# Key/value projection maps split between the prologue and the first six attention trips, with new PSUM banks, load order and norm-statistics schedule

A Trainium2 kernel in raw Bass, reviewed for correctness before it was run.

## The reference

~~~python
import numpy as np
import jax
import jax.numpy as jnp
def _softmax(x, axis=-1):
    return jax.nn.softmax(x, axis=axis)
def _gelu(x):
    return jax.nn.gelu(x, approximate=True)
def _silu(x):
    return jax.nn.silu(x)
def _sigmoid(x):
    return jax.nn.sigmoid(x)
def _layernorm(x, axis=-1, eps=1e-05):
    m = jnp.mean(x, axis=axis, keepdims=True)
    v = jnp.var(x, axis=axis, keepdims=True)
    return (x - m) / jnp.sqrt(v + eps)
def _scatter_add(tgt, idx, src, axis=0):
    return tgt.at[idx].add(src)
def _segment_sum(src, seg, n):
    return jax.ops.segment_sum(src, seg, n)
kernel_name = 'mk_flamingo_gated_d1_seqx_r4_0a0707'
def setup_inputs(seed: int=0):
    np.random.seed(seed)
    _w = jnp.asarray
    def _rec_inputs():
        import jax
        import jax.numpy as jnp
        _rk = jax.random.key(seed)
        x = 7.22e-05 + 1 * jax.random.normal(jax.random.fold_in(_rk, 1), (4, 1024, 256), jnp.float32)
        _lenS = 1024 - jax.random.randint(jax.random.fold_in(_rk, 7), (4,), 0, max(1, 1024 // 4) + 1, jnp.int32)
        _lenS2 = 154 - jax.random.randint(jax.random.fold_in(_rk, 8), (4,), 0, max(1, 154 // 4) + 1, jnp.int32)
        _ctx_768P = jax.random.normal(jax.random.fold_in(_rk, 11), (4, 16, 192), jnp.float32)
        _ctx_768c = jax.random.dirichlet(jax.random.fold_in(_rk, 511), 0.3 * jnp.ones((16,), jnp.float32), (4, 154))
        _ctx_768t = jnp.einsum('bsk,bkd->bsd', _ctx_768c, _ctx_768P)
        _ctx_768t = _ctx_768t * jax.lax.rsqrt(jnp.mean(jnp.square(_ctx_768t)) + 1e-12) * 0.953939
        ctx_768 = -0.000191848 + 0.999787 * (_ctx_768t + 0.3 * jax.random.normal(jax.random.fold_in(_rk, 611), (4, 154, 192), jnp.float32))
        _validS = jnp.arange(1024)[None, :] < _lenS[:, None]
        _validS2 = jnp.arange(154)[None, :] < _lenS2[:, None]
        _causal = jnp.tril(jnp.ones((1024, 1024), dtype=bool))
        mask_BxS2_bk0 = jnp.logical_not(jnp.broadcast_to(_validS2[:, :], (4, 154)))
        _g = jax.random.normal(jax.random.fold_in(_rk, 9001), (2, 1), jnp.float32)
        _g = jnp.sign(_g) * jnp.maximum(jnp.abs(_g), 1.0) + (_g == 0) * 1.0
        g_xattn = _g[0]
        g_ffn = _g[1]
        return (x, ctx_768, mask_BxS2_bk0, g_xattn, g_ffn)
    x, ctx_768, mask_BxS2_bk0, g_xattn, g_ffn = _rec_inputs()
    def _L0_xattn_setup():
        import jax, jax.numpy as jnp
        import numpy as np
        HEADS = 8
        DIM_HEAD = 64
        QUERY_DIM = 256
        CONTEXT_DIM = 192
        INNER = HEADS * DIM_HEAD
        key = jax.random.key(seed)
        ks = jax.random.split(key, 8)
        b, n, j = (4, 512, 512)
        x = jax.random.normal(ks[0], (b, n, QUERY_DIM), dtype=jnp.float32)
        context = jax.random.normal(ks[1], (b, j, CONTEXT_DIM), dtype=jnp.float32)
        mask = jax.random.randint(ks[2], (b, j), 0, 2).astype(jnp.bool_)
        W_q = jax.random.normal(ks[3], (QUERY_DIM, INNER), dtype=jnp.float32) / np.sqrt(QUERY_DIM)
        W_k = jax.random.normal(ks[4], (CONTEXT_DIM, INNER), dtype=jnp.float32) / np.sqrt(CONTEXT_DIM)
        W_v = jax.random.normal(ks[5], (CONTEXT_DIM, INNER), dtype=jnp.float32) / np.sqrt(CONTEXT_DIM)
        W_o = jax.random.normal(ks[6], (INNER, QUERY_DIM), dtype=jnp.float32) / np.sqrt(INNER)
        b_o = jax.random.normal(ks[7], (QUERY_DIM,), dtype=jnp.float32) * 0.01
        return {'x': x, 'context': context, 'mask': mask, 'W_q': W_q, 'W_k': W_k, 'W_v': W_v, 'W_o': W_o, 'b_o': b_o}
    _L0_xattn_all = _L0_xattn_setup()
    _L0_xattn_in = {k: v for k, v in _L0_xattn_all.items() if k in ('W_q', 'W_k', 'W_v', 'W_o', 'b_o')}
    del _L0_xattn_all
    def _L0_ffn_setup():
        import jax, jax.numpy as jnp
        import numpy as np
        HIDDEN = 256
        MOE_INTER = 128
        SHARED_INTER = 512
        N_EXPERTS = 32
        TOP_K = 6
        N_GROUP = 8
        TOPK_GROUP = 4
        ROUTED_SCALE = 2.5
        def _relu2(x):
            return jnp.square(jax.nn.relu(x))
        def _router(x, gate_w, e_bias):
            T = x.shape[0]
            logits = x.astype(jnp.float32) @ gate_w.astype(jnp.float32).T
            scores = jax.nn.sigmoid(logits)
            sc = scores + e_bias[None, :]
            g = sc.reshape(T, N_GROUP, N_EXPERTS // N_GROUP)
            group_scores = jax.lax.top_k(g, 2)[0].sum(-1)
            group_idx = jax.lax.top_k(group_scores, TOPK_GROUP)[1]
            group_mask = jnp.zeros_like(group_scores).at[jnp.arange(T)[:, None], group_idx].set(1.0)
            score_mask = jnp.repeat(group_mask, N_EXPERTS // N_GROUP, axis=1)
            masked = jnp.where(score_mask > 0, sc, 0.0)
            topk_idx = jax.lax.stop_gradient(jax.lax.top_k(masked, TOP_K)[1])
            topk_w = jnp.take_along_axis(scores, topk_idx, axis=1)
            topk_w = topk_w / (topk_w.sum(-1, keepdims=True) + 1e-20)
            topk_w = topk_w * ROUTED_SCALE
            return (topk_idx, topk_w)
        if __name__ == '__main__':
            out = reference(**setup_inputs())
            print(out.shape, out.dtype)
        key = jax.random.key(seed)
        ks = jax.random.split(key, 6)
        s = 0.02
        return {'hidden_states': jax.random.normal(ks[0], (2, 256, HIDDEN), jnp.float32), 'gate_w': jax.random.normal(ks[1], (N_EXPERTS, HIDDEN), jnp.float32) * s, 'e_bias': jnp.zeros((N_EXPERTS,), jnp.float32), 'up_w': jax.random.normal(ks[2], (N_EXPERTS, MOE_INTER, HIDDEN), jnp.float32) * s, 'down_w': jax.random.normal(ks[3], (N_EXPERTS, HIDDEN, MOE_INTER), jnp.float32) * s, 'shared_up_w': jax.random.normal(ks[4], (SHARED_INTER, HIDDEN), jnp.float32) * s, 'shared_down_w': jax.random.normal(ks[5], (HIDDEN, SHARED_INTER), jnp.float32) * s}
    _L0_ffn_all = _L0_ffn_setup()
    _L0_ffn_in = {k: v for k, v in _L0_ffn_all.items() if k in ('gate_w', 'e_bias', 'up_w', 'down_w', 'shared_up_w', 'shared_down_w')}
    del _L0_ffn_all
    return {'x': x, 'ctx_768': ctx_768, 'mask_BxS2_bk0': mask_BxS2_bk0, 'g_xattn': g_xattn, 'g_ffn': g_ffn, 'L0_xattn_W_q': _L0_xattn_in['W_q'], 'L0_xattn_W_k': _L0_xattn_in['W_k'], 'L0_xattn_W_v': _L0_xattn_in['W_v'], 'L0_xattn_W_o': _L0_xattn_in['W_o'], 'L0_xattn_b_o': _L0_xattn_in['b_o'], 'L0_ffn_gate_w': _L0_ffn_in['gate_w'], 'L0_ffn_e_bias': _L0_ffn_in['e_bias'], 'L0_ffn_up_w': _L0_ffn_in['up_w'], 'L0_ffn_down_w': _L0_ffn_in['down_w'], 'L0_ffn_shared_up_w': _L0_ffn_in['shared_up_w'], 'L0_ffn_shared_down_w': _L0_ffn_in['shared_down_w']}
def reference(x, ctx_768, mask_BxS2_bk0, g_xattn, g_ffn, L0_xattn_W_q, L0_xattn_W_k, L0_xattn_W_v, L0_xattn_W_o, L0_xattn_b_o, L0_ffn_gate_w, L0_ffn_e_bias, L0_ffn_up_w, L0_ffn_down_w, L0_ffn_shared_up_w, L0_ffn_shared_down_w):
    import jax
    import jax.numpy as jnp
    def _L0_xattn_ref(x, context, mask, W_q, W_k, W_v, W_o, b_o):
        import jax, jax.numpy as jnp
        import numpy as np
        HEADS = 8
        DIM_HEAD = 64
        QUERY_DIM = 256
        CONTEXT_DIM = 192
        INNER = HEADS * DIM_HEAD
        b, n, _ = x.shape
        j = context.shape[1]
        scale = DIM_HEAD ** (-0.5)
        q = (x @ W_q).reshape(b, n, HEADS, DIM_HEAD)
        k = (context @ W_k).reshape(b, j, HEADS, DIM_HEAD)
        v = (context @ W_v).reshape(b, j, HEADS, DIM_HEAD)
        sim = jnp.einsum('bihd,bjhd->bhij', q, k) * scale
        max_neg = -jnp.finfo(sim.dtype).max
        sim = jnp.where(mask[:, None, None, :], sim, max_neg)
        attn = jax.nn.softmax(sim, axis=-1)
        out = jnp.einsum('bhij,bjhd->bihd', attn, v).reshape(b, n, INNER)
        return out @ W_o + b_o
    def _L0_ffn_ref(hidden_states, gate_w, e_bias, up_w, down_w, shared_up_w, shared_down_w):
        import jax, jax.numpy as jnp
        import numpy as np
        HIDDEN = 256
        MOE_INTER = 128
        SHARED_INTER = 512
        N_EXPERTS = 32
        TOP_K = 6
        N_GROUP = 8
        TOPK_GROUP = 4
        ROUTED_SCALE = 2.5
        def _relu2(x):
            return jnp.square(jax.nn.relu(x))
        def _router(x, gate_w, e_bias):
            T = x.shape[0]
            logits = x.astype(jnp.float32) @ gate_w.astype(jnp.float32).T
            scores = jax.nn.sigmoid(logits)
            sc = scores + e_bias[None, :]
            g = sc.reshape(T, N_GROUP, N_EXPERTS // N_GROUP)
            group_scores = jax.lax.top_k(g, 2)[0].sum(-1)
            group_idx = jax.lax.top_k(group_scores, TOPK_GROUP)[1]
            group_mask = jnp.zeros_like(group_scores).at[jnp.arange(T)[:, None], group_idx].set(1.0)
            score_mask = jnp.repeat(group_mask, N_EXPERTS // N_GROUP, axis=1)
            masked = jnp.where(score_mask > 0, sc, 0.0)
            topk_idx = jax.lax.stop_gradient(jax.lax.top_k(masked, TOP_K)[1])
            topk_w = jnp.take_along_axis(scores, topk_idx, axis=1)
            topk_w = topk_w / (topk_w.sum(-1, keepdims=True) + 1e-20)
            topk_w = topk_w * ROUTED_SCALE
            return (topk_idx, topk_w)
        if __name__ == '__main__':
            out = reference(**setup_inputs())
            print(out.shape, out.dtype)
        B, S, H = hidden_states.shape
        x = hidden_states.reshape(-1, H)
        T = x.shape[0]
        topk_idx, topk_w = _router(x, gate_w, e_bias)
        combine = jnp.zeros((T, N_EXPERTS), topk_w.dtype).at[jnp.arange(T)[:, None], topk_idx].add(topk_w)
        h = _relu2(jnp.einsum('th,eih->tei', x, up_w))
        h = h * combine[:, :, None]
        moe_out = jnp.einsum('tei,ehi->th', h, down_w)
        shared = _relu2(x @ shared_up_w.T) @ shared_down_w.T
        return (moe_out + shared).reshape(B, S, H)
    x = x + jnp.tanh(g_xattn[0]) * _L0_xattn_ref(_layernorm(x, axis=-1), ctx_768, mask_BxS2_bk0, L0_xattn_W_q, L0_xattn_W_k, L0_xattn_W_v, L0_xattn_W_o, L0_xattn_b_o)
    x = x + jnp.tanh(g_ffn[0]) * _L0_ffn_ref(_layernorm(x, axis=-1), L0_ffn_gate_w, L0_ffn_e_bias, L0_ffn_up_w, L0_ffn_down_w, L0_ffn_shared_up_w, L0_ffn_shared_down_w)
    return x
_drawn_inputs = setup_inputs
def setup_inputs(seed=0):
    import zlib
    import numpy as np
    out = dict(_drawn_inputs(seed))
    spreads = {'L0_ffn_e_bias': (0.0, 0.374)}
    factors = {'L0_xattn_b_o': 8.0, 'L0_ffn_gate_w': 3.297, 'L0_ffn_up_w': 2.71}
    for name, (base, spread) in spreads.items():
        noise = np.random.default_rng([zlib.crc32(name.encode()), seed]).standard_normal(out[name].shape)
        drawn = base * np.exp(spread * noise) if base else spread * noise
        out[name] = jnp.asarray(drawn.astype(out[name].dtype))
    for name, factor in factors.items():
        out[name] = (out[name] * factor).astype(out[name].dtype)
    return out
~~~

## The kernel before

This version passed the check below.

Parts that the change does not touch are left out, as marked.

~~~python
from contextlib import ExitStack
import concourse.bass as bass
from concourse import mybir
F32 = mybir.dt.float32
BF16 = mybir.dt.bfloat16
I32 = mybir.dt.int32
U32 = mybir.dt.uint32
U8 = mybir.dt.uint8
ALU = mybir.AluOpType
ACT = mybir.ActivationFunctionType
AX_X = mybir.AxisListType.X
P = 128
EPS = 1e-5
BIG = 3.0e38
MASKED = 2.0 ** 100
RSQRT_MAGIC = 1597463007.0
ROUTED_SCALE = 2.5
N_TOK, D = 4096, 256
NB, J = 4, 154
NH, DH, INNER = 8, 64, 512
KC, MC = D // P, INNER // P
NE, NG, GE, TOPG, TOPK = 32, 8, 4, 4, 6
NT = N_TOK // P
TB = 4
NBLK = NT // TB
JP = 160
NCH = NH * JP // P
BANK_H = (3, 2, 3)
BANK_0 = (0, 3, 5)
HALVES = ((0, 4), (1, 5), (2, 6), (3, 7))
REGION = N_TOK + P
N_TILES = 224
N_PAIRS = N_TILES // 2
DUMMY = NE * REGION
KEY_0, V_SIZE = 32, INNER + 2 * P
WIN = KEY_0 + P + DH
V_AT = NT * D
K_AT = V_AT + NB * V_SIZE
PROB_AT = K_AT + MC * NB * J
Q_AT = PROB_AT + NCH * P
ATT_AT = Q_AT + MC * P
TAIL = NE * 512
RING_BANKS = (0, 1, 2, 3, 6, 5, 7)
FIRST_Q = 11
HEADS_BANK = (7, 6)
CHUNKS = (1, 2, 3, 6, 7, 8, 0, 4, 5, 9)
FULL_KEYS = ((0, 0, 0), (3, 4, P))
LOWER_KEYS = ((0, 1, INNER), (1, 1, INNER + P), (2, 3, 2 * P), (1, 2, 3 * P))
UPPER_KEYS = ((2, 2, 2 * P), (1, 1, 3 * P), (2, 3, INNER), (3, 3, INNER + P))
C_EYE, C_IOTA, C_BASE, C_TRI, C_CUM, C_TILE, C_EXP, C_SEG, C_PAD, C_DST = 0, 128, 160, 192, 320, 448, 672, 673, 674, 675
C_UP = C_DST + TB * TOPK
WARM = 56
AHEAD, STORE_LAG = 8, 15
R_ID, R_W, R_TO, R_BASE, ROW = D, D + TOPK, D + 2 * TOPK, D + 3 * TOPK, D + 3 * TOPK + 2
GAP, FULL = 5, 3
DVE_NORM = tuple(t for t in range(10, NT) if t % 4 in (2, 3))
ACT_NORM = tuple(t for t in range(10, NT) if t % 4 in (0, 1))
ROW_0 = DUMMY - TOPK * N_TOK
EARLY, EARLY_PAIRS, XT_EARLY = 10, 14, 16
SEG_END = (EARLY, EARLY, 12, 16, 20, 24, 28, 30, 31, NT)
NSEG = len(SEG_END)
NTAB = -(-NSEG // 4)
C_ALL = C_UP + 4 * NTAB
TABLES = [(4 * a, min(4, NSEG - 4 * a) * NE) for a in range(NTAB)]
DONE = [-(-((TOPK * P * t + NE * (P - 1)) // P) // 2) for t in SEG_END[:-1]]
assert (TOPK * P * EARLY - NE * (P - 1)) // P >= 2 * EARLY_PAIRS
PART_READY = {0: DONE[1], EARLY: DONE[2], 12: DONE[3], 16: DONE[4], 20: DONE[5], 24: DONE[6]}
PART_LOAD = {DONE[1] + 5 + 11 * t // 5: t for t in range(24)}
PART_LOAD.update({DONE[6] + 5 + 2 * i: 24 + i for i in range(4)})
STORED = sum(p + STORE_LAG < N_PAIRS for p in PART_LOAD)
N_EARLY, N_LAST = len(PART_LOAD), NT - SEG_END[6]
LATE = [(i, s) for i in range(FULL, NBLK) for s in range(8) if i >= GAP or s >= 4][:-2 * TB]
SHARED_STEP = {10 + 11 * k // 3: task for k, task in enumerate(LATE)}
LAST = NBLK - 1
def flamingo_block(nc, x, x_t, ctx_t, mask, g_xattn, g_ffn, w_q, w_k, w_v, w_o, b_o, gate_t, e_bias,
# ... lines 76 to 78 left out
    rows = nc.dram_tensor("routed_rows", [DUMMY + NE * P + P, ROW], F32, kind="Internal").ap()
    parts = nc.dram_tensor("token_parts", [TOPK * N_TOK + N_TILES * P, D], F32, kind="Internal").ap()
    part_tiles = parts[0:TOPK * N_TOK, :].rearrange("(t p k) d -> t p (k d)", p=P, k=TOPK)
    with ExitStack() as ctx:
        def sb(name, shape, dt):
            return ctx.enter_context(nc.sbuf_tensor(name, shape, dt))
        def sem(name):
            return ctx.enter_context(nc.semaphore(name))
        ps = ctx.enter_context(nc.psum_tensor("ps", [P, 8, 512], F32))
# ... lines 88 to 286 left out
            return normed_blk(t // TB)[:, t % TB, :]
        def x2t_bank(b, j):
            return 5 if j == 0 else 4
        def down_bank(t):
            return 4 if t >= NT - TB and t % 2 else 5
        def up_bank(i, s):
            return 4 if i < LAST else s
        def ring_row(p):
            return ring[:, p % AHEAD, :, :] if p % AHEAD < 6 else ring_end[:, p % AHEAD - 6, :, :]
        def xt(p):
            return xt_early[p % 2] if p < XT_EARLY else xt_late[:, p % 2, :]
        block = ctx.enter_context(nc.Block())
        def map_groups():
            for b in range(0, NB, 2):
                for m in range(MC):
                    yield "k", b // 2, m
                for i in range(2):
                    for n in range(2):
                        yield "v", b + i, n
        groups = list(map_groups())
        def saved(eng, g):
            return (g + 2) // 2 if eng == 0 else (g + 1) // 2
        @block.sync
        def _(sp):
            def load_x(i):
                sp.dma_start(x_all[:, 8 * i:8 * i + 8, :], x_tiles[:, 8 * i:8 * i + 8, :]).then_inc(s_x[i], 16)
            def load_x_t(i):
                sp.dma_start(xt_in[:, 8 * i:8 * i + 8, :, :], x_t[:, 8 * i:8 * i + 8, :, :]).then_inc(s_xt[i], 16)
            def load_ctx(b):
                for c in range(2):
                    sp.dma_start(ctx_w[:, c, b:b + 2, KEY_0:KEY_0 + J],
                                 ctx_t[:, c, b * J:(b + 2) * J].rearrange("p (b j) -> p b j", b=2)).then_inc(s_ctx[b // 2], 16)
            load_ctx(0)
            sp.dma_start(wk, w_k).then_inc(s_wk, 16)
            sp.dma_start(wv, w_v).then_inc(s_wv, 16)
            load_ctx(2)
            sp.dma_start(wq, w_q).then_inc(s_wq, 16)
            load_x(0)
            load_x_t(0)
            sp.dma_start(wo, w_o).then_inc(s_wo, 16)
            for i in range(1, 4):
                load_x(i)
                load_x_t(i)
            sp.wait_ge(s_ready, 1)
            sp.dma_start(rows[DUMMY:DUMMY + NE * P, :].rearrange("(t p) d -> p t d", p=P),
                         pad_row[:].unsqueeze(1).broadcast_to([P, NE, ROW])).then_inc(s_zf, 16)
            sp.dma_start(w_shared[:], w_sh).then_inc(s_sh, 16)
            for i in range(2):
                sp.wait_ge(s_hq, NT // 2 * (i + 1))
                sp.dma_start(w_exp[:, 8 * i:8 * i + 8, :], w_moe[:, 8 * i:8 * i + 8, :]).then_inc(s_we[i], 16)
            sp.wait_ge(s_av, NT)
            sp.dma_start(w_exp[:, 16:NE, :], w_moe[:, 16:NE, :]).then_inc(s_we[2], 16)
# ... lines 339 to 363 left out
            for p in range(N_PAIRS):
# ... lines 365 to 371 left out
                if p == EARLY_PAIRS:
                    for i in range(3):
                        sp.wait_ge(s_sca[i], 16 * 24 * len(range(i, NBLK, 3)))
                    sp.wait_ge(s_zf, 16 * (NE + 1))
                load_rows(p)
# ... lines 377 to 391 left out
        def _(pool):
# ... lines 393 to 403 left out
            nc.gpsimd.memset(masked[:, :, NE:NE + 2], -BIG)
            nc.gpsimd.memset(mean_w, 1.0 / D).then_inc(s_clr, 1)
            pool.wait_ge(s_ready, 1)
            def add_bias(t):
# ... lines 408 to 423 left out
            def slot_step(T, k):
                if k == 0:
                    pool.wait_ge(s_hq, T + 2)
                elif k == 1 and T < NT:
                    pool.wait_ge(s_sc, T + 1)
# ... lines 429 to 503 left out
            for p in range(N_PAIRS):
# ... lines 505 to 508 left out
                for j in range(2):
                    nc.gpsimd.indirect_dma_start(
                        parts, bass.IndirectOffsetOnAxis(ap=place[:, p // 2 % 8, p % 2 * 2 + j:p % 2 * 2 + j + 1], axis=0),
                        y_sb[p % 8][:, j * D:(j + 1) * D], None,
                        bounds_check=bound, oob_is_err=False).then_inc(s_ys[p % 8], 16)
        @block.scalar
        def _(act):
            A = nc.scalar
            act.dma_start(gates[:, 0:1], g_xattn.partition_broadcast(P)).then_inc(s_const, 16)
            act.dma_start(gates[:, 1:2], g_ffn.partition_broadcast(P)).then_inc(s_const, 16)
            act.dma_start(cst[:], consts).then_inc(s_const, 16)
            act.dma_start(bias_o[:], b_o.partition_broadcast(P)).then_inc(s_const, 16)
            act.dma_start(bias_e[:], e_bias.partition_broadcast(P)).then_inc(s_const, 16)
            act.dma_start(gate_w[:], gate_t).then_inc(s_const, 16)
            act.dma_start(mask_u8, mask.rearrange("b j -> (b j)").partition_broadcast(P)).then_inc(s_mrow, 16)
            def save_q(T):
                act.wait_ge(s_hq, T + 1)
                A.activation(q_t[T % 2].rearrange("p m n -> p (m n)"), ps[:, 4, :], ACT.Copy).then_inc(s_q, 1)
            for g, (kind, b, n) in enumerate(groups):
                if g % 2:
                    continue
                bank = RING_BANKS[g % 7]
                act.wait_ge(s_mp, g + 1)
                if g == FIRST_Q + 3:
                    save_q(0)
                if g == 6:
                    act.wait_ge(s_const, 16 * 6)
                    A.activation(tanh_g[:], gates[:], ACT.Tanh).then_inc(s_tanh, 1)
                    act.drain()
                if g == 12:
                    act.wait_ge(s_wo, 16)
                    A.activation(wo, wo, ACT.Copy, scale=tanh_g[:, 0:1]).then_inc(s_wos, 1)
                if kind == "k":
                    A.activation(k_all[:, n, 2 * b * J:2 * (b + 1) * J], ps[:, bank, 0:2 * J], ACT.Copy,
                                 scale=DH ** -0.5).then_inc(s_ma, 1)
                else:
                    w = 2 * P if n else INNER
                    A.activation(v_all[b][:, INNER * n:INNER * n + w], ps[:, bank, 0:w], ACT.Copy).then_inc(s_ma, 1)
            def exps(T, q):
                if q < 2:
                    act.wait_ge(s_max, 2 * T + q + 1)
                if q == 0 and T >= 3:
                    act.wait_ge(s_ptp, 2 * T - 4)
                for i in range(BANK_H[q]):
                    h = BANK_0[q] + i
                    ins = A.activation(prob[T % 3][:, h * JP:h * JP + J], ps[:, q, i * J:(i + 1) * J], ACT.Exp,
                                       bias=nmax[:, T % 2, h:h + 1], scale=rstd1[:, T:T + 1], accum_out=esum[:, T % 2, h:h + 1])
                ins.then_inc(s_exp, 1)
            def normalise(T):
                act.wait_ge(s_rs, T + 1)
                for h in range(NH):
                    p1 = prob[T % 3][:, h * JP:h * JP + J]
                    ins = A.activation(p1, p1, ACT.Copy, scale=rsum[:, T % 2, h:h + 1])
                ins.then_inc(s_pna, 1)
            def save_prob_t(T, g):
                if g <= 1:
                    act.wait_ge(s_ptp, 2 * T + g + 1)
                if g == 0 and T >= 1:
                    act.wait_ge(s_hq, T + 4)
                n = 256 if g == 2 else 512
                A.activation(prob_t[:, 512 * g:512 * g + n], ps[:, (3, 6, 3)[g], 0:n], ACT.Copy).then_inc(s_pt, 1)
            def save_heads(T):
                act.wait_ge(s_hq, T + 5)
                A.activation(att_t.rearrange("p (a n) -> p a n", a=2), ps[:, HEADS_BANK[1]:HEADS_BANK[0] + 1, D:2 * D],
                             ACT.Copy).then_inc(s_at, 1)
            def hidden(i, s):
                act.wait_ge(s_up, 4 * i + s + 1)
# ... lines 576 to 589 left out
            def save_x2t(b, j):
# ... lines 591 to 593 left out
                A.activation(x2t[b][:, :, 256 * j:256 * j + 256].rearrange("p c (t n) -> p c t n", t=2),
                             ps[:, x2t_bank(b, j), :].rearrange("p (t c n) -> p c t n", t=2, c=KC), ACT.Copy).then_inc(s_x2t, 1)
            def logits_exp(b):
                act.wait_ge(s_lg, b + 1)
                if b >= 1:
                    act.wait_ge(s_lt, b)
                A.activation(exp_t[:], ps[:, 5, 0:P], ACT.Exp, scale=-1.0).then_inc(s_le, 1)
            for T in range(NT + 3):
                if T >= 3:
                    save_heads(T - 3)
                if T + 1 < NT:
                    save_q(T + 1)
                if 2 <= T < NT + 2:
                    save_prob_t(T - 2, 0)
# ... lines 608 to 615 left out
                else:
                    if T < NT:
                        exps(T, 0)
                        if T % 4 != 1:
                            exps(T, 1)
                    if 2 <= T < NT + 2:
                        save_prob_t(T - 2, 1)
                        save_prob_t(T - 2, 2)
                    if T < NT:
                        if T % 4 == 1:
                            exps(T, 1)
                        exps(T, 2)
                if T - 1 in ACT_NORM:
                    normalise(T - 1)
                if T % 4 == 3 and T >= 7:
                    logits_exp((T - 7) // 4)
            act.wait_ge(s_av, NT)
            for i in range(2):
                for s in range(4):
                    hidden(i, s)
            save_x2t(7, 0)
            save_x2t(7, 1)
            logits_exp(7)
            for i in range(2, GAP):
                for s in range(4):
                    hidden(i, s)
            def save_rows_t(p):
# ... lines 643 to 645 left out
                if p == XT_EARLY:
                    act.wait_ge(s_sca[1], 16 * 24 * 3)
                A.activation(xt(p), ps[:, p % 2, :], ACT.Copy).then_inc(s_xts, 1)
            regs = [[act.alloc_register(f"act_exp_{i}_{j}") for j in range(4)] for i in range(2)]
            def copy_up(p):
# ... lines 651 to 656 left out
                for j in range(2):
                    e = act.snap(regs[p // 2 % 2][p % 2 * 2 + j], min_val=0, max_val=NE - 1)
                    ins = A.activation(w_up[p % 2][:, j, :], w_exp[:, bass.ds(e, 1), 0:256].rearrange("p a n -> p (a n)"), ACT.Copy)
                ins.then_inc(s_ewu, 1)
            def save_out(p):
# ... lines 662 to 701 left out
        def _(dve):
            V = nc.vector
            def newton(var, y, a, half, tmp):
                V.tensor_scalar(a, var, EPS, None, ALU.add)
                V.tensor_scalar(half, var, EPS, -0.5, ALU.add, ALU.mult)
                dve.drain()
                V.tensor_scalar(tmp.bitcast(I32), a.bitcast(I32), 1, None, ALU.logical_shift_right)
                dve.drain()
                V.tensor_scalar(y.bitcast(I32), tmp.bitcast(I32), -1.0, RSQRT_MAGIC, ALU.mult, ALU.add)
                dve.drain()
                for _ in range(3):
# ... lines 713 to 717 left out
                    dve.drain()
            def constants():
                dve.wait_ge(s_const, 16 * 6)
                dve.wait_ge(s_tanh, 1)
                dve.wait_ge(s_mrow, 16)
                V.tensor_scalar(mask_bf[:].rearrange("p b j -> p (b j)"), mask_u8, -1.0, MASKED / DH, ALU.add, ALU.mult).then_inc(s_mask, 1)
                V.tensor_copy(tri_bf[:], cst[:, C_TRI:C_TRI + P])
                V.tensor_scalar(bias_o[:], bias_o[:], tanh_g[:, 0:1], None, ALU.mult)
                dve.wait_ge(s_clr, 1)
                V.memset(pad_row[:, R_BASE:R_BASE + 1], 1.0).then_inc(s_ready, 1)
            def stats(t):
                dve.wait_ge(s_x[t // 8], 16)
                for i in range(2):
                    ins = V.bn_stats(st1[:, t % 4 + i, :], x_all[:, t + i, :])
                ins.then_inc(s_var, 1)
                dve.drain()
                for i in range(2):
                    V.bn_aggr(mv1[:, t + i, :], st1[:, t % 4 + i, :])
            def norm_in_scale(a, b):
                dve.drain()
                n = slice(a, b)
                newton(mv1[:, n, 1], rstd1[:, n], nwt[:, 0, n], nwt[:, 1, n], nwt[:, 2, n])
            for g, (kind, b, n) in enumerate(groups):
                if g % 2 == 0:
                    continue
                bank = RING_BANKS[g % 7]
                dve.wait_ge(s_mp, g + 1)
                if kind == "k":
                    V.tensor_scalar(k_all[:, n, 2 * b * J:2 * (b + 1) * J], ps[:, bank, 0:2 * J], DH ** -0.5, None,
                                    ALU.mult).then_inc(s_mv, 1)
                else:
                    w = 2 * P if n else INNER
                    V.tensor_copy(v_all[b][:, INNER * n:INNER * n + w], ps[:, bank, 0:w]).then_inc(s_mv, 1)
                if g == 5:
                    stats(0)
                    stats(2)
                    norm_in_scale(0, 4)
                if g == 7:
                    constants()
                if g == 11:
                    dve.wait_ge(s_wm, 1)
                    for c in range(KC):
                        ins = V.tensor_tensor(wq[:, c, :], wq[:, c, :], ps[:, 4, :], ALU.subtract)
                    ins.then_inc(s_wc, 1)
                    stats(4)
                    stats(6)
                    norm_in_scale(4, 8)
            def maxima(T, q):
                if q == 0:
                    dve.wait_ge(s_sc, T + 1)
                h, n = BANK_0[q], BANK_H[q]
                V.tensor_reduce(nmax[:, T % 2, h:h + n], ps[:, q, 0:n * J].rearrange("p (a j) -> p a j", a=n),
                                op=ALU.max, axis=AX_X, negate=True)
            def scale_maxima(T, a, b):
                dve.drain()
                V.tensor_scalar(nmax[:, T % 2, a:b], nmax[:, T % 2, a:b], rstd1[:, T:T + 1], None, ALU.mult).then_inc(s_max, 1)
            def invert(T):
                dve.wait_ge(s_exp, 3 * T + 3)
                V.reciprocal(rsum[:, T % 2, :], esum[:, T % 2, :]).then_inc(s_rs, 1)
# ... lines 777 to 788 left out
            def norm_out(b):
                mv, y = mv2[:, b % 2 * TB:(b % 2 + 1) * TB, :], rstd2[:]
                a, half, tmp = [nwt[:, i, 0:TB] for i in range(3)]
                r, w = normed_blk(max(b - 1, 0)), weight[:]
                dve.drain()
                V.tensor_scalar(a, mv[:, :, 1], EPS, None, ALU.add)
                V.tensor_scalar(half, mv[:, :, 1], EPS, -0.5, ALU.add, ALU.mult)
                if b >= 1:
                    V.tensor_reduce(w, picked[:], op=ALU.add, axis=AX_X)
                    V.tensor_scalar(r[:, :, R_TO:R_TO + TOPK], cst[:, C_DST:C_DST + TB * TOPK].rearrange("p (t k) -> p t k", t=TB),
                                    float(TB * (b - 1) * P * TOPK), None, ALU.add)
                dve.drain()
                V.tensor_scalar(tmp.bitcast(I32), a.bitcast(I32), 1, None, ALU.logical_shift_right)
# ... lines 802 to 831 left out
                for i in range(TB):
                    T = TB * b + i
                    V.tensor_scalar(normed(T)[:, 0:D], x_all[:, T, :], mv[:, i, 0:1], rstd2[:, i:i + 1],
                                    ALU.subtract, ALU.mult).then_inc(s_xn2, 1)
            def add_shared(i, h):
                dve.wait_ge(s_dn, 2 * i + h + 1)
                x2 = x_all[:, TB * i + 2 * h:TB * i + 2 * h + 2, :].rearrange("p t d -> p (t d)")
                V.scalar_tensor_tensor(x2, ps[:, 6 + h, :], tanh_g[:, 1:2], x2, ALU.mult, ALU.add).then_inc(s_acc, 1)
            def add_late(t):
                dve.wait_ge(s_dn2, t - TB * FULL + 1)
# ... lines 842 to 922 left out
            def router_weights(b):
# ... lines 924 to 926 left out
                V.tensor_scalar(r[:, :, R_TO:R_TO + TOPK], cst[:, C_DST:C_DST + TB * TOPK].rearrange("p (t k) -> p t k", t=TB),
                                float(TB * b * P * TOPK), None, ALU.add)
                dve.drain()
                V.tensor_reduce(total[:], w, op=ALU.add, axis=AX_X)
                dve.drain()
                V.tensor_scalar(total[:], total[:], 1e-20, None, ALU.add)
                dve.drain()
                V.reciprocal(total[:], total[:])
                dve.drain()
                V.tensor_scalar(total[:], total[:], tanh_g[:, 1:2], ROUTED_SCALE, ALU.mult, ALU.mult)
                dve.drain()
                V.tensor_tensor(r[:, :, R_W:R_W + TOPK], w, total[:].unsqueeze(2).broadcast_to([P, TB, TOPK]),
                                ALU.mult).then_inc(s_slot, 1)
            for T in range(NT + 3):
                if T < NT:
                    maxima(T, 0)
                    scale_maxima(T, 0, BANK_0[1])
                    maxima(T, 1)
                    maxima(T, 2)
                    scale_maxima(T, BANK_0[1], NH)
                if T % 4 == 0 and T >= 8:
                    residual_add(T - 3)
                    router_groups()
                if T - 1 in DVE_NORM:
                    dve.drain()
                    normalise(T - 1)
                if T < 6:
                    stats(8 + 4 * T)
                    stats(10 + 4 * T)
                if T == 2:
                    norm_in_scale(8, 20)
                if T == 5:
                    norm_in_scale(20, NT)
                if T >= 3:
                    if T % 4 or T < 8:
                        residual_add(T - 3)
                    residual_stats(T - 3)
                if T % 4 == 1 and T >= 9:
                    router_slots((T - 9) // 4)
                if T == NT + 2:
                    V.memset(x_n2c[:, :, R_BASE:ROW], 0.0)
                if T % 4 == 2 and T >= 6:
                    norm_out((T - 6) // 4)
                if T % 4 == 0 and T >= 8:
                    router_select((T - 8) // 4)
                if T < NT:
                    invert(T)
                if T % 4 == 3 and T >= 7:
                    router_scores((T - 7) // 4)
            add_shared(0, 0)
            add_shared(0, 1)
            router_scores(7)
            router_groups()
            router_select(7)
            add_shared(1, 0)
            router_slots(7)
            router_weights(7)
            add_shared(1, 1)
            dve.wait_ge(s_cnt, 1)
            V.scalar_tensor_tensor(end_i[:], ps[0:1, 4, 32:32 + NE], -1.0, base_e[0:1, :], ALU.add, ALU.add).then_inc(s_end, 1)
            V.tensor_tensor(tiles_i, ps[:, 4, 0:4 * NTAB], cst[:, C_UP:C_UP + 4 * NTAB], ALU.add)
            dve.drain()
            V.tensor_scalar(tiles_i, tiles_i, 7, None, ALU.logical_shift_right)
            dve.drain()
            V.tensor_copy(tiles_c.rearrange("p s a n -> p (s a n)"), tiles_i)
            dve.drain()
            V.tensor_tensor(tiles_bf[:], tiles_c[:, 0, :, :], tiles_c[:, 1, :, :], ALU.subtract)
            V.tensor_tensor(tiles_f, tiles_c[:, 0, :, :], tiles_c[:, 1, :, :], ALU.subtract).then_inc(s_til, 1)
            V.tensor_scalar(spill, iota_t, float(P), cst[:, C_PAD:C_PAD + 1], ALU.mult, ALU.add)
            dve.drain()
            V.tensor_scalar(tile_key[:], spill, float(ROW_0 + 1 - TOPK * N_TOK), None, ALU.add)
            dve.wait_ge(s_cum, 1)
            V.tensor_copy(cum[:], ps[:, 4, 64:64 + 2 * NTAB:2])
            dve.drain()
            V.tensor_tensor(excl[:], cum[:], tiles_f[:, :, 0], ALU.subtract)
            V.tensor_tensor(skip[:], tiles_c[:, 0, :, 0], cum[:], ALU.subtract)
            dve.drain()
            for a, (_, n) in enumerate(TABLES):
                V.tensor_scalar(skip_m[0:n, a * P:(a + 1) * P], skip[0:n, a:a + 1].broadcast_to([n, P]), float(P),
                                cst[0:n, C_SEG:C_SEG + 1], ALU.mult, ALU.add)
                V.tensor_scalar(inside[0:n, a, 0:N_TILES], cst[0:n, C_TILE:C_TILE + N_TILES], excl[0:n, a:a + 1], None, ALU.is_ge)
            dve.drain()
            for a, (_, n) in enumerate(TABLES):
                V.scalar_tensor_tensor(inside[0:n, a, 0:N_TILES], cst[0:n, C_TILE:C_TILE + N_TILES], cum[0:n, a:a + 1],
                                       inside[0:n, a, 0:N_TILES], ALU.is_lt, ALU.mult).then_inc(s_pst, 1)
# ... lines 1012 to 1014 left out
            dve.drain()
            V.tensor_scalar(row_i[:], tile_key[0:1, :], -1.0, None, ALU.add).then_inc(s_row, 1)
            add_shared(2, 0)
            add_shared(2, 1)
# ... lines 1019 to 1035 left out
            def relu_square(p):
# ... lines 1037 to 1039 left out
                dve.drain()
                V.scalar_tensor_tensor(h_t[p % 3], h, 0.0, r, ALU.max, ALU.mult).then_inc(s_eht, 1)
            def save_out(p):
                dve.wait_ge(s_ed, p + 1)
# ... lines 1044 to 1106 left out
        def _(pe):
            M = nc.tensor.matmul
# ... lines 1109 to 1112 left out
            pe.wait_ge(s_wk, 16)
            def queries(T):
                if T % 8 == 0:
                    pe.wait_ge(s_xt[T // 8], 16)
                if T >= 1:
                    pe.wait_ge(s_q, T)
                if T >= 9 and T % TB == 1:
                    pe.wait_ge(s_x2t, 2 * ((T - 9) // TB) + 2)
                for m in range(MC):
                    for c in range(KC):
                        ins = M(ps[:, 4, m * P:(m + 1) * P], wq[:, c, m * P:(m + 1) * P], xt_in[:, T, c, :],
                                start=c == 0, stop=c == KC - 1, skip_group_check=True)
                return ins
            def two_heads(h, c):
                return wv[:, c, :].rearrange("p (g n) -> p g n", g=2)[:, :, h * DH:(h + 1) * DH]
            def map_half(b, bank, half, h, key, at, c):
                return M(ps[half * DH:(half + 1) * DH, bank, at:at + P], ctx_w[:, c, b, KEY_0 + key:KEY_0 + key + DH], two_heads(h, c),
                         start=c == 0, stop=c == 1, skip_group_check=True)
            def values_map(b, bank):
                for h, key, at in ((0, 0, 0), (3, KEY_0, P)):
                    for c in range(2):
                        M(ps[:, bank, at:at + P], ctx_w[:, c, b, KEY_0 + key:KEY_0 + key + P], two_heads(h, c), start=c == 0,
                          stop=c == 1, skip_group_check=True)
                for h, low, high, at in ((2, DH, 0, 2 * P), (1, KEY_0 + DH, KEY_0, 3 * P)):
                    for c in range(2):
                        map_half(b, bank, 0, h, low, at, c)
                        ins = map_half(b, bank, 1, h, high, at, c)
                return ins
            def ends_map(b, bank):
                for h, key, at in ((0, P, 0), (1, -KEY_0, P)):
                    for c in range(2):
                        map_half(b, bank, 0, h, key, at, c)
                        ins = map_half(b, bank, 1, h + 2, key, at, c)
                return ins
            for g, (kind, b, n) in enumerate(groups):
                bank = RING_BANKS[g % 7]
                if g >= 7:
                    pe.wait_ge((s_ma, s_mv)[(g - 7) % 2], saved((g - 7) % 2, g - 7))
                if kind == "k":
                    if n == 0:
                        pe.wait_ge(s_ctx[b], 32)
                    for c in range(2):
                        ins = M(ps[:, bank, 0:2 * J], wk[:, c, n * P:(n + 1) * P], ctx_w[:, c, 2 * b:2 * b + 2, KEY_0:KEY_0 + J],
                                start=c == 0, stop=c == 1)
                else:
                    if b == 0 and n == 0:
                        pe.wait_ge(s_wv, 16)
                    ins = (ends_map if n else values_map)(b, bank)
                ins.then_inc(s_mp, 1)
                if g == FIRST_Q - 2:
                    pe.wait_ge(s_wq, 16)
                    for c in range(KC):
                        ins = M(ps[:, 4, :], mean_w, wq[:, c, :], start=c == 0, stop=c == KC - 1)
                    ins.then_inc(s_wm, 1)
                if g == FIRST_Q + 2:
                    pe.wait_ge(s_wc, 1)
                    queries(0).then_inc(s_hq, 1)
            queries(1).then_inc(s_hq, 1)
            pe.wait_ge(s_ma, saved(0, len(groups) - 1))
            pe.wait_ge(s_mv, saved(1, len(groups) - 1))
            pe.wait_ge(s_mask, 1)
            def bank_free(T, q):
                if T >= 1:
                    pe.wait_ge(s_exp, 3 * T - 2 + q)
            def mask_row(b, q):
                r = slice(0, DH) if q == 0 else slice(DH, 2 * DH)
                return M(ps[:, q, 0:BANK_H[q] * J].rearrange("p (h j) -> p h j", j=J), ones_bf[r, :],
                         mask_bf[r, b:b + 1, :].broadcast_to([DH, BANK_H[q], J]), start=True, stop=False,
                         skip_group_check=True)
            def head(T, m, half):
                b = T // (NT // NB)
                h = HALVES[m][half]
                q = 0 if h < BANK_0[1] else 1 if h < BANK_0[2] else 2
                r = slice(half * DH, (half + 1) * DH)
                at = (h - BANK_0[q]) * J
                return M(ps[:, q, at:at + J], q_t[T % 2][r, m, :], k_all[r, m, b * J:(b + 1) * J], start=False, stop=True,
                         skip_group_check=True)
            def scores(T):
                b = T // (NT // NB)
                pe.wait_ge(s_q, T + 1)
                bank_free(T, 1)
# ... lines 1194 to 1228 left out
            def heads_out(T):
# ... lines 1230 to 1248 left out
                for i in range(4):
                    head_piece(T, 1, lower, LOWER_KEYS[i], False, True)
                    ins = head_piece(T, 0, upper, UPPER_KEYS[i], False, True)
                ins.then_inc(s_hq, 1)
            def attn_out(T):
                pe.wait_ge(s_at, T + 1)
                if T == 0:
                    pe.wait_ge(s_wos, 1)
                for m in range(MC):
                    ins = M(ps[:, 7, 0:D], att_t[:, (m + 2) % MC * P:((m + 2) % MC + 1) * P], wo[:, m, :], start=m == 0, stop=m == MC - 1,
                            skip_group_check=True)
                ins.then_inc(s_av, 1)
            def normed_2_t(b, j):
# ... lines 1262 to 1266 left out
                for i in range(2):
                    T = TB * b + 2 * j + i
# ... lines 1269 to 1319 left out
            def up_late(i, s):
                if s == 0:
                    pe.wait_ge(s_x2t, 2 * i + 2)
                if i < LAST:
                    pe.wait_ge(s_relu, 4 * i + s)
                for c in range(KC):
                    ins = M(ps[:, up_bank(i, s), :], up_sh[:, c, s, :], x2t[i][:, c, :], start=c == 0, stop=c == KC - 1)
                ins.then_inc(s_up, 1)
            def down_late(t):
# ... lines 1329 to 1335 left out
                for s in range(4):
                    ins = M(ps[:, down_bank(t), t % 2 * D:(t % 2 + 1) * D], h[:, s, t % TB * P:(t % TB + 1) * P], down_sh[:, s, :],
                            start=s == 0, stop=s == 3, skip_group_check=True)
                ins.then_inc(s_dn2, 1)
            for T in range(NT + 3):
                if T < NT:
                    scores(T)
                elif T == NT + 1:
                    for s in range(3):
                        up(0, s)
                elif T == NT + 2:
                    up(0, 3)
                if 2 <= T < NT + 2:
                    probs_t(T - 2, 0)
                if T % 4 == 3 and T >= 7:
                    normed_2_t((T - 7) // 4, 0)
                    normed_2_t((T - 7) // 4, 1)
                if T >= 3:
                    attn_out(T - 3)
                if T % 4 == 1 and T >= 9:
                    ranks((T - 9) // 4)
                if 2 <= T < NT + 2:
                    probs_t(T - 2, 1)
                    probs_t(T - 2, 2)
                if T + 2 < NT:
                    ins = queries(T + 2)
                    if T < 2:
                        ins.then_inc(s_hq, 1)
                if T % 4 == 3 and T >= 7:
                    logits((T - 7) // 4)
                if 2 <= T < NT + 2:
                    heads_out(T - 2)
                if T % 4 == 3 and T >= 7:
                    logits_t((T - 7) // 4)
            for s in range(4):
                up(1, s)
            down(0, 0)
            normed_2_t(7, 0)
            normed_2_t(7, 1)
            down(0, 1)
            logits(7)
# ... lines 1377 to 1385 left out
            pe.wait_ge(s_slot, NBLK)
            for a, (s, n) in enumerate(TABLES):
                for i in range(2):
                    at = 2 * (i * NTAB + a)
# ... lines 1390 to 1393 left out
            pe.wait_ge(s_til, 1)
            for a, (_, n) in enumerate(TABLES):
                at = 64 + 2 * a
                for i in range(a):
# ... lines 1398 to 1481 left out
_INS = ["x", "x_t", "ctx_t", "mask", "g_xattn", "g_ffn", "w_q", "w_k", "w_v", "w_o", "b_o", "gate_t", "e_bias",
        "w_sh", "w_moe", "consts"]
def kernel(x, ctx_768, mask_BxS2_bk0, g_xattn, g_ffn, L0_xattn_W_q, L0_xattn_W_k, L0_xattn_W_v, L0_xattn_W_o,
# ... lines 1485 to 1535 left out
    for name in _INS:
        a = np.ascontiguousarray(arrays[name])
        feeds[f"in_{name}"] = a
        args.append(nc.dram_tensor(f"in_{name}", a.shape, mybir.dt.from_np(a.dtype), kind="ExternalInput").ap())
    out = nc.dram_tensor("out", arrays["x"].shape, F32, kind="ExternalOutput").ap()
# ... lines 1541 to 1544 left out
~~~

## The change

The prologue now computes only what the first query tiles need: keys for batches 0 and 1, the value maps of batch 0, the centred query weights and the first norm scales. The other ten key and value maps run inside trips 0 to 5 of the attention loop, in PSUM banks 3, 5, 6 and 7 before those banks take up their steady-state work. Weight loads, layer-norm statistics and the engine-side saves are reordered to match, so the first scores start sooner.

~~~diff
--- before.py
+++ after.py
@@ -39,10 +39,13 @@
 PROB_AT = K_AT + MC * NB * J
 Q_AT = PROB_AT + NCH * P
 ATT_AT = Q_AT + MC * P
 TAIL = NE * 512
-RING_BANKS = (0, 1, 2, 3, 6, 5, 7)
-FIRST_Q = 11
+MAPS = ([("k", 0, m) for m in range(MC)] + [("v", 0, 0), ("v", 0, 1)] + [("k", 1, m) for m in range(MC)]
+        + [("v", b, n) for b in range(1, NB) for n in range(2)])
+MAP_BANKS = (0, 1, 2, 3, 6, 5, 3, 5, 6, 7, 3, 5, 5, 5, 5, 5)
+HEAD_MAPS = 6
+MAP_SLOT = {0: (6, 7, 8, 9), 1: (10, 11), 2: (12,), 3: (13,), 4: (14,), 5: (15,)}
 HEADS_BANK = (7, 6)
 CHUNKS = (1, 2, 3, 6, 7, 8, 0, 4, 5, 9)
 FULL_KEYS = ((0, 0, 0), (3, 4, P))
 LOWER_KEYS = ((0, 1, INNER), (1, 1, INNER + P), (2, 3, 2 * P), (1, 2, 3 * P))
@@ -295,16 +298,8 @@
             return ring[:, p % AHEAD, :, :] if p % AHEAD < 6 else ring_end[:, p % AHEAD - 6, :, :]
         def xt(p):
             return xt_early[p % 2] if p < XT_EARLY else xt_late[:, p % 2, :]
         block = ctx.enter_context(nc.Block())
-        def map_groups():
-            for b in range(0, NB, 2):
-                for m in range(MC):
-                    yield "k", b // 2, m
-                for i in range(2):
-                    for n in range(2):
-                        yield "v", b + i, n
-        groups = list(map_groups())
         def saved(eng, g):
             return (g + 2) // 2 if eng == 0 else (g + 1) // 2
         @block.sync
         def _(sp):
@@ -317,13 +312,13 @@
                     sp.dma_start(ctx_w[:, c, b:b + 2, KEY_0:KEY_0 + J],
                                  ctx_t[:, c, b * J:(b + 2) * J].rearrange("p (b j) -> p b j", b=2)).then_inc(s_ctx[b // 2], 16)
             load_ctx(0)
             sp.dma_start(wk, w_k).then_inc(s_wk, 16)
+            sp.dma_start(wq, w_q).then_inc(s_wq, 16)
             sp.dma_start(wv, w_v).then_inc(s_wv, 16)
-            load_ctx(2)
-            sp.dma_start(wq, w_q).then_inc(s_wq, 16)
             load_x(0)
             load_x_t(0)
+            load_ctx(2)
             sp.dma_start(wo, w_o).then_inc(s_wo, 16)
             for i in range(1, 4):
                 load_x(i)
                 load_x_t(i)
@@ -523,28 +518,25 @@
             act.dma_start(mask_u8, mask.rearrange("b j -> (b j)").partition_broadcast(P)).then_inc(s_mrow, 16)
             def save_q(T):
                 act.wait_ge(s_hq, T + 1)
                 A.activation(q_t[T % 2].rearrange("p m n -> p (m n)"), ps[:, 4, :], ACT.Copy).then_inc(s_q, 1)
-            for g, (kind, b, n) in enumerate(groups):
-                if g % 2:
-                    continue
-                bank = RING_BANKS[g % 7]
+            def save_map(g):
+                kind, b, n = MAPS[g]
                 act.wait_ge(s_mp, g + 1)
-                if g == FIRST_Q + 3:
-                    save_q(0)
-                if g == 6:
-                    act.wait_ge(s_const, 16 * 6)
-                    A.activation(tanh_g[:], gates[:], ACT.Tanh).then_inc(s_tanh, 1)
-                    act.drain()
-                if g == 12:
-                    act.wait_ge(s_wo, 16)
-                    A.activation(wo, wo, ACT.Copy, scale=tanh_g[:, 0:1]).then_inc(s_wos, 1)
                 if kind == "k":
-                    A.activation(k_all[:, n, 2 * b * J:2 * (b + 1) * J], ps[:, bank, 0:2 * J], ACT.Copy,
+                    A.activation(k_all[:, n, 2 * b * J:2 * (b + 1) * J], ps[:, MAP_BANKS[g], 0:2 * J], ACT.Copy,
                                  scale=DH ** -0.5).then_inc(s_ma, 1)
                 else:
                     w = 2 * P if n else INNER
-                    A.activation(v_all[b][:, INNER * n:INNER * n + w], ps[:, bank, 0:w], ACT.Copy).then_inc(s_ma, 1)
+                    A.activation(v_all[b][:, INNER * n:INNER * n + w], ps[:, MAP_BANKS[g], 0:w], ACT.Copy).then_inc(s_ma, 1)
+            save_map(0)
+            save_map(2)
+            act.wait_ge(s_const, 16 * 6)
+            A.activation(tanh_g[:], gates[:], ACT.Tanh).then_inc(s_tanh, 1)
+            save_map(4)
+            save_q(0)
+            act.wait_ge(s_wo, 16)
+            A.activation(wo, wo, ACT.Copy, scale=tanh_g[:, 0:1]).then_inc(s_wos, 1)
             def exps(T, q):
                 if q < 2:
                     act.wait_ge(s_max, 2 * T + q + 1)
                 if q == 0 and T >= 3:
@@ -624,8 +616,11 @@
                     if T < NT:
                         if T % 4 == 1:
                             exps(T, 1)
                         exps(T, 2)
+                for g in MAP_SLOT.get(T, ()):
+                    if g % 2 == 0:
+                        save_map(g)
                 if T - 1 in ACT_NORM:
                     normalise(T - 1)
                 if T % 4 == 3 and T >= 7:
                     logits_exp((T - 7) // 4)
@@ -736,33 +731,28 @@
             def norm_in_scale(a, b):
                 dve.drain()
                 n = slice(a, b)
                 newton(mv1[:, n, 1], rstd1[:, n], nwt[:, 0, n], nwt[:, 1, n], nwt[:, 2, n])
-            for g, (kind, b, n) in enumerate(groups):
-                if g % 2 == 0:
-                    continue
-                bank = RING_BANKS[g % 7]
+            def save_map(g):
+                kind, b, n = MAPS[g]
                 dve.wait_ge(s_mp, g + 1)
                 if kind == "k":
-                    V.tensor_scalar(k_all[:, n, 2 * b * J:2 * (b + 1) * J], ps[:, bank, 0:2 * J], DH ** -0.5, None,
+                    V.tensor_scalar(k_all[:, n, 2 * b * J:2 * (b + 1) * J], ps[:, MAP_BANKS[g], 0:2 * J], DH ** -0.5, None,
                                     ALU.mult).then_inc(s_mv, 1)
                 else:
                     w = 2 * P if n else INNER
-                    V.tensor_copy(v_all[b][:, INNER * n:INNER * n + w], ps[:, bank, 0:w]).then_inc(s_mv, 1)
-                if g == 5:
-                    stats(0)
-                    stats(2)
-                    norm_in_scale(0, 4)
-                if g == 7:
-                    constants()
-                if g == 11:
-                    dve.wait_ge(s_wm, 1)
-                    for c in range(KC):
-                        ins = V.tensor_tensor(wq[:, c, :], wq[:, c, :], ps[:, 4, :], ALU.subtract)
-                    ins.then_inc(s_wc, 1)
-                    stats(4)
-                    stats(6)
-                    norm_in_scale(4, 8)
+                    V.tensor_copy(v_all[b][:, INNER * n:INNER * n + w], ps[:, MAP_BANKS[g], 0:w]).then_inc(s_mv, 1)
+            save_map(1)
+            save_map(3)
+            dve.wait_ge(s_wm, 1)
+            for c in range(KC):
+                ins = V.tensor_tensor(wq[:, c, :], wq[:, c, :], ps[:, 4, :], ALU.subtract)
+            ins.then_inc(s_wc, 1)
+            constants()
+            stats(0)
+            stats(2)
+            save_map(5)
+            norm_in_scale(0, 4)
             def maxima(T, q):
                 if q == 0:
                     dve.wait_ge(s_sc, T + 1)
                 h, n = BANK_0[q], BANK_H[q]
@@ -949,19 +939,15 @@
                     router_groups()
                 if T - 1 in DVE_NORM:
                     dve.drain()
                     normalise(T - 1)
-                if T < 6:
-                    stats(8 + 4 * T)
-                    stats(10 + 4 * T)
-                if T == 2:
-                    norm_in_scale(8, 20)
-                if T == 5:
-                    norm_in_scale(20, NT)
                 if T >= 3:
                     if T % 4 or T < 8:
                         residual_add(T - 3)
                     residual_stats(T - 3)
+                if T < 7:
+                    stats(4 + 4 * T)
+                    stats(6 + 4 * T)
                 if T % 4 == 1 and T >= 9:
                     router_slots((T - 9) // 4)
                 if T == NT + 2:
                     V.memset(x_n2c[:, :, R_BASE:ROW], 0.0)
@@ -970,8 +956,15 @@
                 if T % 4 == 0 and T >= 8:
                     router_select((T - 8) // 4)
                 if T < NT:
                     invert(T)
+                for g in MAP_SLOT.get(T, ()):
+                    if g % 2:
+                        save_map(g)
+                if T == 2:
+                    norm_in_scale(4, 16)
+                if T == 6:
+                    norm_in_scale(16, NT)
                 if T % 4 == 3 and T >= 7:
                     router_scores((T - 7) // 4)
             add_shared(0, 0)
             add_shared(0, 1)
@@ -1143,12 +1136,14 @@
                     for c in range(2):
                         map_half(b, bank, 0, h, key, at, c)
                         ins = map_half(b, bank, 1, h + 2, key, at, c)
                 return ins
-            for g, (kind, b, n) in enumerate(groups):
-                bank = RING_BANKS[g % 7]
-                if g >= 7:
-                    pe.wait_ge((s_ma, s_mv)[(g - 7) % 2], saved((g - 7) % 2, g - 7))
+            def key_or_value_map(g):
+                kind, b, n = MAPS[g]
+                bank = MAP_BANKS[g]
+                if g >= 10:
+                    before = max(k for k in range(g) if MAP_BANKS[k] == bank)
+                    pe.wait_ge((s_ma, s_mv)[before % 2], saved(before % 2, before))
                 if kind == "k":
                     if n == 0:
                         pe.wait_ge(s_ctx[b], 32)
                     for c in range(2):
@@ -1158,19 +1153,21 @@
                     if b == 0 and n == 0:
                         pe.wait_ge(s_wv, 16)
                     ins = (ends_map if n else values_map)(b, bank)
                 ins.then_inc(s_mp, 1)
-                if g == FIRST_Q - 2:
-                    pe.wait_ge(s_wq, 16)
-                    for c in range(KC):
-                        ins = M(ps[:, 4, :], mean_w, wq[:, c, :], start=c == 0, stop=c == KC - 1)
-                    ins.then_inc(s_wm, 1)
-                if g == FIRST_Q + 2:
-                    pe.wait_ge(s_wc, 1)
-                    queries(0).then_inc(s_hq, 1)
+            for g in range(MC):
+                key_or_value_map(g)
+            pe.wait_ge(s_wq, 16)
+            for c in range(KC):
+                ins = M(ps[:, 4, :], mean_w, wq[:, c, :], start=c == 0, stop=c == KC - 1)
+            ins.then_inc(s_wm, 1)
+            for g in range(MC, HEAD_MAPS):
+                key_or_value_map(g)
+            pe.wait_ge(s_wc, 1)
+            queries(0).then_inc(s_hq, 1)
             queries(1).then_inc(s_hq, 1)
-            pe.wait_ge(s_ma, saved(0, len(groups) - 1))
-            pe.wait_ge(s_mv, saved(1, len(groups) - 1))
+            pe.wait_ge(s_ma, saved(0, HEAD_MAPS - 2))
+            pe.wait_ge(s_mv, saved(1, HEAD_MAPS - 1))
             pe.wait_ge(s_mask, 1)
             def bank_free(T, q):
                 if T >= 1:
                     pe.wait_ge(s_exp, 3 * T - 2 + q)
@@ -1344,8 +1341,13 @@
                     for s in range(3):
                         up(0, s)
                 elif T == NT + 2:
                     up(0, 3)
+                if T == 2:
+                    pe.wait_ge(s_ma, saved(0, 10))
+                if T == 7:
+                    pe.wait_ge(s_ma, saved(0, 14))
+                    pe.wait_ge(s_mv, saved(1, 15))
                 if 2 <= T < NT + 2:
                     probs_t(T - 2, 0)
                 if T % 4 == 3 and T >= 7:
                     normed_2_t((T - 7) // 4, 0)
@@ -1360,8 +1362,10 @@
                 if T + 2 < NT:
                     ins = queries(T + 2)
                     if T < 2:
                         ins.then_inc(s_hq, 1)
+                for g in MAP_SLOT.get(T, ()):
+                    key_or_value_map(g)
                 if T % 4 == 3 and T >= 7:
                     logits((T - 7) // 4)
                 if 2 <= T < NT + 2:
                     heads_out(T - 2)
~~~

## The check

The check is the build for the chip, then a run in the instruction-level simulator with its race detector on. The run must end, and the outputs must be finite and agree with the reference within bounds. The ways it can end:

A. it passes
B. a data race: two accesses to the same memory (SBUF, PSUM or DRAM) that nothing orders, a PSUM bank conflict among them
C. a semaphore race: a wait that different increments can meet, or an increment or clear that is not ordered with a wait and can change what the wait sees
D. deadlock or hang: instructions wait on each other for ever, whether the build finds the cycle, the simulator stops, or the run times out
E. NaN or inf turns up in an output or on the way
F. wrong values: finite, but they differ from the reference by more than the check allows
G. a read of memory that was never written or still holds another tile's data, or an access out of bounds
H. the build refuses the kernel: no space, an operand or instruction that the hardware rules do not allow, or a check of the builder such as low-precision accumulation
I. the chip stops the program with an error

## The review, before the run

**Map semaphores.** PE runs maps 0..15 in order, and `s_mp` rises by one for each. ACT saves the even maps (`s_ma`) and DVE the odd ones (`s_mv`), each in ascending order. `saved(0, 4)` = 3 and `saved(1, 5)` = 3, so all six head maps are out of PSUM before `scores(0)`. Each semaphore has a single incrementing engine.

**PSUM banks.**
- Maps 6, 7 and 8 reuse banks 3, 5 and 6, already freed by that head wait. Map 9 is the first map in bank 7.
- Map 10 (bank 3) waits for `s_ma` >= 4, which is map 6. Map 11 (bank 5) waits for `s_mv` >= 4, which is map 7.
- At T=2, `saved(0, 10)` = 6 covers maps 6, 8 and 10, so `probs_t(0, ...)` gets banks 3 and 6 clean.
- Bank 7 (map 9) is covered before `heads_out(0)` by map 12's wait for `s_mv` >= 6.
- Maps 12 to 15 chain through bank 5 on alternating engines: `s_mv` 6, `s_ma` 7, `s_mv` 7, `s_ma` 8.
- The T=7 waits (8 and 8) precede `normed_2_t(0, 0)`, the next user of bank 5.
- Bank 4: `s_wm` orders the mean matmul before DVE's read, and `s_wc` orders that read before `queries(0)`.

**Data readiness.** Batch 1 values are first used at T=10 and batch 2 keys at T=16, both after the T=7 waits. The new `k_all` columns are disjoint from those PE is reading. Map 6 waits for `s_ctx[1]`.

**Deadlock.** Each in-loop map from map 10 on waits on a save that ACT or DVE makes at the end of the previous trip. Those saves need only PE work already issued. Trips 0 to 7 show no cycle.

**Norm statistics.** The prologue covers tiles 0..3. `4 + 4T` and `6 + 4T` for T<7 cover 4..31. By T=2 tiles through 15 are ready for `norm_in_scale(4, 16)`; by T=6 tiles through 31 are ready for the rest. First uses are T=4 and T=16. `s_var` still gets 16 increments in tile order. The `nwt` slices of the two in-loop calls are disjoint from those of `norm_out`.

**Storage lifetime.** `wv` and `ctx_w` are now read until T=5, and `wk` until T=0. If their storage were shared with something written early in the loop, that would be a new hazard. The allocation lines are not shown. DVE work from T=6 on is safe, because its `save_map(15)` has already waited for `s_mp` 16.

**Least trusted place: `tanh_g` on ACT.** The old prologue had `A.activation(tanh_g[:], gates[:], ACT.Tanh)`, then `act.drain()`, and later the `wo` scaling. The new one keeps the Tanh and drops the drain. ACT then runs `save_map(4)`, `save_q(0)`, `act.wait_ge(s_wo, 16)` and `A.activation(wo, wo, ACT.Copy, scale=tanh_g[:, 0:1])`.

None of the waits in between carries Tanh's completion back to ACT:
- `s_mp` 5 comes from PE, which by then has waited on loads but on nothing that follows Tanh.
- `s_hq` 1 comes from `queries(0)`, which follows `s_wc`. DVE raises `s_wc` before `constants()` waits for `s_tanh`.
- `s_wo` is a DMA.
- PE's wait for `s_ma` 3 comes after `queries(0)`.

The write and the read are therefore tied only by program order on one engine. The Trainium skill ("VectorE: DVE Perf Modes") says program order does not make a same-engine read-after-write safe, and it includes a ScalarE accumulator result used as the next op's `scale`. It also found one intervening Vector op enough on silicon, so values would probably be right here with two ACT ops between. A race detector that wants an explicit edge would still report it. The kernel drains before such reads throughout DVE, even with other instructions between.

**Numerics.** The arithmetic is unchanged, and finite values are expected.

Chances: A 37%, B 50%, C 2%, D 4%, E 1%, F 3%, G 2%, H 1%, I 0%.

Forecast: B

## The result

The version failed with a data race.

~~~text
RaceCondition: Single-core race (core 0)
READ(tanh_g) without proper synchronization with prior op WRITE(tanh_g) which is Activation instruction #10, but this READ is only synchronized with Activation instructions through #0.
Prior Instruction I-3542 : ACT Activation wait:S[constants_loaded]>=96 out=[dt.float32@tanh_g_set:[[2, 128], [1, 2]]] in=[dt.float32@gates_set:[[2, 128], [1, 2]], 0, 1, 0] func=ActivationFunctionType.Tanh  update:S[tanh_ready]++1
Current Instruction I-3548 : ACT Activation wait:S[output_weights_loaded]>=16 out=[dt.float32@hid_set+3072:[[4096, 128], [1, 1024]]] in=[dt.float32@hid_set+3072:[[4096, 128], [1, 1024]], 0, dt.float32@tanh_g_set:[[2, 128], [1, 1]], 0] func=ActivationFunctionType.Copy  update:S[output_weights_scaled]++1
~~~

## The repair

A later version passed the same check. Against the failing version:

~~~diff
--- before.py
+++ after.py
@@ -526,18 +526,19 @@
                     A.activation(k_all[:, n, 2 * b * J:2 * (b + 1) * J], ps[:, MAP_BANKS[g], 0:2 * J], ACT.Copy,
                                  scale=DH ** -0.5).then_inc(s_ma, 1)
                 else:
                     w = 2 * P if n else INNER
                     A.activation(v_all[b][:, INNER * n:INNER * n + w], ps[:, MAP_BANKS[g], 0:w], ACT.Copy).then_inc(s_ma, 1)
             save_map(0)
             save_map(2)
             act.wait_ge(s_const, 16 * 6)
             A.activation(tanh_g[:], gates[:], ACT.Tanh).then_inc(s_tanh, 1)
+            act.drain()
             save_map(4)
             save_q(0)
             act.wait_ge(s_wo, 16)
             A.activation(wo, wo, ACT.Copy, scale=tanh_g[:, 0:1]).then_inc(s_wos, 1)
             def exps(T, q):
                 if q < 2:
                     act.wait_ge(s_max, 2 * T + q + 1)
                 if q == 0 and T >= 3:
                     act.wait_ge(s_ptp, 2 * T - 4)
~~~

## Why

**The fault.** On the Scalar engine the new prologue writes `tanh_g` with `A.activation(tanh_g[:], gates[:], ACT.Tanh).then_inc(s_tanh, 1)`. It later reads it in `A.activation(wo, wo, ACT.Copy, scale=tanh_g[:, 0:1])`. The old prologue had `act.drain()` directly after the Tanh. The rewrite of the `groups` loop into straight-line `save_map` calls dropped it.

Between write and read ACT runs `save_map(4)` and `save_q(0)`, with three waits. To order the read, one of those waits would have to be met by something that itself waited for the Tanh. None is:

- `save_map(4)` waits for `s_mp` to reach 5. PE raises it after map 4, and its shown waits to that point are for loads.
- `save_q(0)` waits for `s_hq` to reach 1, which comes from `queries(0)`. PE waits there for `s_wc`. DVE raises `s_wc` before it calls `constants()`, which holds `dve.wait_ge(s_tanh, 1)`.
- `act.wait_ge(s_wo, 16)` is met by a DMA that SP issues before `sp.wait_ge(s_ready, 1)`. Nothing after the Tanh reaches it.
- PE's shown waits on ACT's work begin with `pe.wait_ge(s_q, T)` in `queries(1)`, and `pe.wait_ge(s_ma, saved(0, HEAD_MAPS - 2))` follows. Both stand after `queries(0)`.

So ACT issues the read with no completion of its own Tanh carried back to it. The tool says this: the write is "Activation instruction #10" and the READ is "only synchronized with Activation instructions through #0". Program order on the engine is not counted.

The old version needed the drain as well. Its `wo` scaling came at `g == 12`, after `s_mp` 13. By then PE's shown waits on ACT's saves went no further than `s_ma` 3 (map 11 reusing the bank of map 4), and the Tanh stands after that third save. DVE reached `constants()` at `g == 7`, while PE's shown waits on DVE went no further than the save of map 5. No semaphore chain in the shown lines covered the Tanh there either.

**The repair.** It adds one line, `act.drain()`, after the Tanh and before `save_map(4)`. The Trainium skill ("PSUM — Partial Sum Buffer") says a drain waits for the engine to go fully idle. On that statement the Tanh has finished before ACT goes on to `save_map(4)`, so the repair orders the read and does not merely silence the report. It restores the old version's ordering.

The repair changes nothing else. The map split, `MAP_BANKS`, `MAP_SLOT`, the load order, the statistics schedule and the T=2 and T=7 waits had no part in this failure, and they stand unchanged in the version that passed.

**Not settled.** The failing run is known here by this report alone, which does not show what values it would have produced. Lines left out could hold other readers of `tanh_g`; the passing run shows only that the check accepts them.

## On a chip

The harm on a chip is not known. A stale `tanh_g` would scale `wo` by the wrong factor and spoil the attention output without any error. The Trainium skill ("VectorE: DVE Perf Modes") reports stale reads for back-to-back dependent ops, a ScalarE accumulator output used as the next op's `scale` among them, and reports that one intervening DVE op removes it. Here two activations and three waits stand between, but no figure is given for intervening ScalarE ops, so safety would rest on timing and not on an ordering.

## The review in hindsight

The review was right in letter and in cause. The deciding step was to list each wait between the Tanh and the `wo` scaling and ask whether it carries Tanh's completion back to ACT. It found that `s_wc` is raised "before `constants()` waits for `s_tanh`", and that PE's wait on `s_ma` comes only after `queries(0)`. That agrees with the tool's "through #0".

One flaw is the weighting. Having said that a detector wanting an explicit edge "would still report it", the review still gave A 37%. The kernel's own habit pointed further: the old code drained after this very Tanh, although three activations (the saves of maps 6, 8 and 10) stood between it and its reader there.

A smaller one is the step from "one intervening Vector op enough on silicon" to "values would probably be right here with two ACT ops between". That carries a Vector engine measurement over to ScalarE without evidence, though the review hedged it.

## What to carry to other kernels

When a loop is unrolled or reordered, list every drain and wait the old code had and say for each what now does its work. For a value written and later read on the same engine, the race detector counted neither program order nor the instructions in between in this run: check whether a drain stands between, or whether a wait there traces back to the write's completion. Trace each such wait to its incrementer and check what that engine had itself waited for by then.
